# Rebalancing the output-weight low halves between two engines, and spreading the output-weight and value-page loads across the attention steps

A Trainium2 kernel in raw Bass, reviewed for correctness before it was run.

## The reference

~~~python
import numpy as np
import jax
import jax.numpy as jnp
def _softmax(x, axis=-1):
    return jax.nn.softmax(x, axis=axis)
def _gelu(x):
    return jax.nn.gelu(x, approximate=True)
def _silu(x):
    return jax.nn.silu(x)
def _sigmoid(x):
    return jax.nn.sigmoid(x)
def _layernorm(x, axis=-1, eps=1e-05):
    m = jnp.mean(x, axis=axis, keepdims=True)
    v = jnp.var(x, axis=axis, keepdims=True)
    return (x - m) / jnp.sqrt(v + eps)
def _scatter_add(tgt, idx, src, axis=0):
    return tgt.at[idx].add(src)
def _segment_sum(src, seg, n):
    return jax.ops.segment_sum(src, seg, n)
kernel_name = 'mk_cond_resid_d2_seqx_r8_8d8e6d'
def setup_inputs(seed: int=0):
    np.random.seed(seed)
    _w = jnp.asarray
    def _rec_inputs():
        import jax
        import jax.numpy as jnp
        _rk = jax.random.key(seed)
        x = -7.109e-05 + 0.9999 * jax.random.normal(jax.random.fold_in(_rk, 1), (32, 32, 512), jnp.float32)
        _lenS = 32 - jax.random.randint(jax.random.fold_in(_rk, 7), (32,), 0, max(1, 32 // 4) + 1, jnp.int32)
        _lenS2 = 32 - jax.random.randint(jax.random.fold_in(_rk, 8), (32,), 0, max(1, 32 // 4) + 1, jnp.int32)
        itok_B_0_30 = jax.random.randint(jax.random.fold_in(_rk, 11), (32,), 0, 31, jnp.int32)
        itok_Bx16_0_63 = jax.random.randint(jax.random.fold_in(_rk, 12), (32, 16), 0, 64, jnp.int32)
        itok_B_207_1644 = jax.random.randint(jax.random.fold_in(_rk, 13), (32,), 207, 1645, jnp.int32)
        return (x, itok_B_0_30, itok_Bx16_0_63, itok_B_207_1644)
    x, itok_B_0_30, itok_Bx16_0_63, itok_B_207_1644 = _rec_inputs()
    def _L0_cond_setup():
        import jax, jax.numpy as jnp
        import numpy as np
        B, C, D, T, S = (64, 32, 32, 512, 32)
        key = jax.random.key(seed)
        k1, k2, k3 = jax.random.split(key, 3)
        x = jax.random.normal(k1, (B, C, T), dtype=jnp.float32)
        subjects = jax.random.randint(k2, (B,), 0, S, dtype=jnp.int64)
        weights = jax.random.normal(k3, (S, C, D), dtype=jnp.float32) * (1.0 / np.sqrt(C))
        return {'x': x, 'subjects': subjects, 'weights': weights}
    _L0_cond_all = _L0_cond_setup()
    _L0_cond_in = {k: v for k, v in _L0_cond_all.items() if k in ('weights',)}
    del _L0_cond_all
    def _L1_cond_setup():
        import jax, jax.numpy as jnp
        import numpy as np
        B, S, HID = (4, 128, 512)
        D, HQ, HK = (128, 32, 8)
        PAGES, PSIZE, NPP = (64, 32, 16)
        THETA = 10000.0
        EPS = 1e-06
        SCALE = 1.0 / float(np.sqrt(D))
        def _rmsnorm(t, w):
            var = jnp.mean(t * t, axis=-1, keepdims=True)
            return t * jax.lax.rsqrt(var + EPS) * w
        def _rope(t, pos):
            inv_freq = 1.0 / THETA ** (jnp.arange(0, D, 2, dtype=jnp.float32) / D)
            freqs = pos[..., None].astype(jnp.float32) * inv_freq
            cos = jnp.cos(freqs)[:, :, None, :]
            sin = jnp.sin(freqs)[:, :, None, :]
            t1, t2 = (t[..., :D // 2], t[..., D // 2:])
            return jnp.concatenate([t1 * cos - t2 * sin, t2 * cos + t1 * sin], axis=-1)
        key = jax.random.key(seed)
        ks = jax.random.split(key, 10)
        x = jax.random.normal(ks[0], (B, S, HID), jnp.float32)
        Wq = jax.random.normal(ks[1], (HQ * D, HID), jnp.float32) * 0.02
        Wk = jax.random.normal(ks[2], (HK * D, HID), jnp.float32) * 0.02
        Wv = jax.random.normal(ks[3], (HK * D, HID), jnp.float32) * 0.02
        Wo = jax.random.normal(ks[4], (HID, HQ * D), jnp.float32) * 0.02
        q_norm_w = jax.random.uniform(ks[5], (D,), jnp.float32)
        k_norm_w = jax.random.uniform(ks[6], (D,), jnp.float32)
        k_cache = jax.random.normal(ks[7], (PAGES, PSIZE, HK, D), jnp.float32)
        v_cache = jax.random.normal(ks[8], (PAGES, PSIZE, HK, D), jnp.float32)
        block_table = jnp.arange(B * NPP, dtype=jnp.int32).reshape(B, NPP)
        cache_seqlens = jax.random.randint(ks[9], (B,), 0, 475).astype(jnp.int32)
        return dict(x=x, Wq=Wq, Wk=Wk, Wv=Wv, Wo=Wo, q_norm_w=q_norm_w, k_norm_w=k_norm_w, k_cache=k_cache, v_cache=v_cache, block_table=block_table, cache_seqlens=cache_seqlens)
    _L1_cond_all = _L1_cond_setup()
    _L1_cond_in = {k: v for k, v in _L1_cond_all.items() if k in ('Wq', 'Wk', 'Wv', 'Wo', 'q_norm_w', 'k_norm_w', 'k_cache', 'v_cache')}
    del _L1_cond_all
    return {'x': x, 'itok_B_0_30': itok_B_0_30, 'itok_Bx16_0_63': itok_Bx16_0_63, 'itok_B_207_1644': itok_B_207_1644, 'L0_cond_weights': _L0_cond_in['weights'], 'L1_cond_Wq': _L1_cond_in['Wq'], 'L1_cond_Wk': _L1_cond_in['Wk'], 'L1_cond_Wv': _L1_cond_in['Wv'], 'L1_cond_Wo': _L1_cond_in['Wo'], 'L1_cond_q_norm_w': _L1_cond_in['q_norm_w'], 'L1_cond_k_norm_w': _L1_cond_in['k_norm_w'], 'L1_cond_k_cache': _L1_cond_in['k_cache'], 'L1_cond_v_cache': _L1_cond_in['v_cache']}
def reference(x, itok_B_0_30, itok_Bx16_0_63, itok_B_207_1644, L0_cond_weights, L1_cond_Wq, L1_cond_Wk, L1_cond_Wv, L1_cond_Wo, L1_cond_q_norm_w, L1_cond_k_norm_w, L1_cond_k_cache, L1_cond_v_cache):
    import jax
    import jax.numpy as jnp
    def _L0_cond_ref(x, subjects, weights):
        import jax, jax.numpy as jnp
        import numpy as np
        B, C, D, T, S = (64, 32, 32, 512, 32)
        w = weights[subjects]
        return jnp.einsum('bct,bcd->bdt', x, w)
    def _L1_cond_ref(x, Wq, Wk, Wv, Wo, q_norm_w, k_norm_w, k_cache, v_cache, block_table, cache_seqlens):
        import jax, jax.numpy as jnp
        import numpy as np
        B, S, HID = (4, 128, 512)
        D, HQ, HK = (128, 32, 8)
        PAGES, PSIZE, NPP = (64, 32, 16)
        THETA = 10000.0
        EPS = 1e-06
        SCALE = 1.0 / float(np.sqrt(D))
        def _rmsnorm(t, w):
            var = jnp.mean(t * t, axis=-1, keepdims=True)
            return t * jax.lax.rsqrt(var + EPS) * w
        def _rope(t, pos):
            inv_freq = 1.0 / THETA ** (jnp.arange(0, D, 2, dtype=jnp.float32) / D)
            freqs = pos[..., None].astype(jnp.float32) * inv_freq
            cos = jnp.cos(freqs)[:, :, None, :]
            sin = jnp.sin(freqs)[:, :, None, :]
            t1, t2 = (t[..., :D // 2], t[..., D // 2:])
            return jnp.concatenate([t1 * cos - t2 * sin, t2 * cos + t1 * sin], axis=-1)
        bsz, seqlen, _ = x.shape
        q = jnp.einsum('bsd,ed->bse', x, Wq).reshape(bsz, seqlen, HQ, D)
        k = jnp.einsum('bsd,ed->bse', x, Wk).reshape(bsz, seqlen, HK, D)
        v = jnp.einsum('bsd,ed->bse', x, Wv).reshape(bsz, seqlen, HK, D)
        q = _rmsnorm(q, q_norm_w)
        k = _rmsnorm(k, k_norm_w)
        pos = cache_seqlens[:, None] + jnp.arange(seqlen)[None, :]
        q = _rope(q, pos)
        k = _rope(k, pos)
        L = NPP * PSIZE
        kc = k_cache[block_table].reshape(bsz, L, HK, D)
        vc = v_cache[block_table].reshape(bsz, L, HK, D)
        k_all = jnp.concatenate([kc, k], axis=1)
        v_all = jnp.concatenate([vc, v], axis=1)
        valid_c = jnp.arange(L)[None, :] < cache_seqlens[:, None]
        valid = jnp.concatenate([valid_c, jnp.ones((bsz, seqlen), dtype=bool)], axis=1)
        rep = HQ // HK
        k_all = jnp.repeat(k_all, rep, axis=2)
        v_all = jnp.repeat(v_all, rep, axis=2)
        scores = jnp.einsum('bqhd,bkhd->bhqk', q, k_all) * SCALE
        scores = jnp.where(valid[:, None, None, :], scores, -1e+30)
        probs = jax.nn.softmax(scores, axis=-1)
        o = jnp.einsum('bhqk,bkhd->bqhd', probs, v_all)
        o = o.reshape(bsz, seqlen, HQ * D)
        return jnp.einsum('bse,de->bsd', o, Wo)
    x = x + _L0_cond_ref(x, itok_B_0_30, L0_cond_weights)
    x = x + _L1_cond_ref(x, L1_cond_Wq, L1_cond_Wk, L1_cond_Wv, L1_cond_Wo, L1_cond_q_norm_w, L1_cond_k_norm_w, L1_cond_k_cache, L1_cond_v_cache, itok_Bx16_0_63, itok_B_207_1644)
    return x
_drawn_inputs = setup_inputs
def setup_inputs(seed=0):
    import zlib
    import numpy as np
    out = dict(_drawn_inputs(seed))
    spreads = {}
    factors = {'L1_cond_Wk': 51.442,
     'L1_cond_Wv': 63.273,
     'L1_cond_q_norm_w': 3.514,
     'L1_cond_k_norm_w': 49.187,
     'L1_cond_k_cache': 8.0,
     'L1_cond_v_cache': 8.0}
    for name, (base, spread) in spreads.items():
        noise = np.random.default_rng([zlib.crc32(name.encode()), seed]).standard_normal(out[name].shape)
        drawn = base * np.exp(spread * noise) if base else spread * noise
        out[name] = jnp.asarray(drawn.astype(out[name].dtype))
    for name, factor in factors.items():
        out[name] = (out[name] * factor).astype(out[name].dtype)
    return out
~~~

## The kernel before

This version passed the check below.

Parts that the change does not touch are left out, as marked.

~~~python
from contextlib import ExitStack
import numpy as np
import concourse.bass as bass
from concourse import mybir
F32 = mybir.dt.float32
F32R = mybir.dt.float32r
F16 = mybir.dt.float16
I32 = mybir.dt.int32
ALU = mybir.AluOpType
ACT = mybir.ActivationFunctionType
SP_ENGINE = mybir.EngineType.SP
AX_X = mybir.AxisListType.X
P = 128
B, SEQ, HID = 32, 32, 512
D, HQ, HK = 128, 32, 8
PAGES, PSIZE, NPP = 64, 32, 16
L = NPP * PSIZE
KEYS = L + SEQ
EPS = 1e-6
SCALE = 1.0 / float(np.sqrt(D))
MASKED = 1e30
HALF_D = D // 2
MASK_W = SEQ + L + SEQ
GB = P // SEQ
NG = B // GB
KC = HID // P
CH = 512
HPC = CH // D
SCALE_BITS = 14
P_SCALE = 2.0**SCALE_BITS
FLOOR_QK, FLOOR_V = 1e-12, 1e-25
BIGGEST = 1e38
SPLIT = 2 * PSIZE
BLK = HPC * SPLIT
NHALF = HK // HPC
NCH = L // P
TWO_PI = 2.0 * np.pi
# ... lines 38 to 40 left out
ROUND_MAGIC = 1.5 * 2.0**23
PI_BELOW = 3.1415925
def words(tile):
    return tile[:].bitcast(F32)
def build(nc, x, seq_idx, table, seqlens, l0_w, wq, wk, wv, wo_t, qw, kw, k_cache, v_cache,
          ident_d, key_pos_d, inv_freq_d, tok_pos_d, block_mask_d, out):
    persist = ExitStack()
    NKCH = PAGES // GB
    ROWS2 = 2 * P
    NWV = HK * D // ROWS2
    NWO = HQ // 2
    NSCAN = 2 * NKCH + NWV + NWO
    NSUM = NSCAN + NG
    NTOP = 5
    QS, KS, VS, WS = 0, 1, 2, 3
    def allocate(stack):
        def sb(name, shape, dt=F32):
            return stack.enter_context(nc.sbuf_tensor(name, shape, dt))
        def psum(name, shape):
            return stack.enter_context(nc.psum_tensor(name, shape, F32))
        return sb, psum
    def sem(name):
        return persist.enter_context(nc.semaphore(name))
    k_pages_t = nc.dram_tensor("k_pages_t", (PAGES, D, NHALF * BLK), F16).ap()
    k_new_t = nc.dram_tensor("k_new_t", (B, D, NHALF * BLK), F16).ap()
    q_t = nc.dram_tensor("q_t", (B, D, HK * BLK), F16).ap()
    v_pages = nc.dram_tensor("v_pages", (PAGES * PSIZE, HK * 2 * D), F16).ap()
    v_new = nc.dram_tensor("v_new", (B, SEQ, HK, 2 * D), F16).ap()
    x0_d = nc.dram_tensor("x0_d", (NG, P, HID), F32).ap()
    sb, _ = allocate(persist)
    ident = sb("ident", [P, P])
    page_ids = sb("page_ids", [1, B * NPP], I32)
    v_row = sb("v_row", [P, B * NCH], I32)
    bound = sb("bound", [P, 4])
    power = sb("power", [P, 4])
# ... lines 76 to 83 left out
    key_pos = sb("key_pos", [P, MASK_W])
    vn = [sb(f"vn{i}", [4 * SEQ, HK // 2, 2, 2 * D], F16) for i in range(2)]
    phase1 = ExitStack()
    sb, psum = allocate(phase1)
# ... lines 88 to 99 left out
    block_mask = sb("block_mask", [P, GB])
    page_of = sb("page_of", [P, B * NCH])
    subj_all = sb("subj_all", [P, B], I32)
    w_rows = sb("w_rows", [P, NG], I32)
# ... lines 104 to 114 left out
    NCN = 3
    c_nat = [sb(f"c_nat{i}", [P, HK * D]) for i in range(NCN)]
    c_stage = [sb(f"c_stage{i}", [P, 2 * HK * D], F16) for i in range(2)]
    x0 = sb("x0", [P, NG, HID])
    abs_sums = sb("abs_sums", [P, NSUM])
# ... lines 120 to 127 left out
    NPJ = 3
# ... lines 129 to 137 left out
    NST = 6
# ... lines 139 to 147 left out
    for i in range(2):
        kt.append(sb(f"kt{i}", [P, (NPP + 1) * NHALF * BLK], F16))
        qt.append(sb(f"qt{i}", [P, HK, BLK], F16))
    vs = [sb(f"vs{i}", [P, NCH, HK, 2, D], F16) for i in range(2)]
    mask = [sb(f"mask{i}", [P, MASK_W]) for i in range(2)]
    NPR = 6
# ... lines 154 to 157 left out
    NPT = 4
    pt_hi = [sb(f"pt_hi{i}", [P, NCH, P], F16) for i in range(NPT)]
    pt_lo = [sb(f"pt_lo{i}", [P, NCH, P], F16) for i in range(NPT)]
    ptn = [sb(f"ptn{i}", [4 * SEQ, 2, P], F16) for i in range(2)]
    wo_hi = sb("wo_hi", [P, HQ, HID], F16)
    wo_lo = sb("wo_lo", [P, HQ, HID], F16)
    ot_hi = sb("ot_hi", [P, HQ, GB, SEQ], F16)
    ot_lo = sb("ot_lo", [P, HQ, GB, SEQ], F16)
    result = [sb(f"result{i}", [P, HID]) for i in range(2)]
    NWS = 3
    wo_nat = [sb(f"wo_nat{i}", [P, HID]) for i in range(NWS)]
    y_part_sum = wo_nat[0]
    ps_s = psum("ps_s", [P, 3 * CH])
    NTB = 3
# ... lines 172 to 196 left out
    d_vn = [sem(f"d_vn{i}") for i in range(2)]
    d_wo = [sem(f"d_wo{i}") for i in range(NWS)]
    d_res = [sem(f"d_res{i}") for i in range(2)]
    d_out = [sem(f"d_out{i}") for i in range(2)]
# ... lines 201 to 206 left out
    v_rec, p_norm = sem("v_rec"), sem("p_norm")
    a_wohi, v_wolo, p_wosc, p_wolo = sem("a_wohi"), sem("v_wolo"), sem("p_wosc"), sem("p_wolo")
    a_othi, v_otlo, t_y, v_y, v_res = sem("a_othi"), sem("v_otlo"), sem("t_y"), sem("v_y"), sem("v_res")
    chunks = [("q", wq, c) for c in range(HK)] + [("k", wk, 0), ("k", wk, 1), ("v", wv, 0), ("v", wv, 1)]
    units = [(c, g) for c in range(len(chunks)) for g in range(NG)]
    NU = len(units)
    NN = NG * (HK + NHALF)
# ... lines 214 to 222 left out
    PER_UNIT = {u: [] for u in range(NU)}
# ... lines 224 to 233 left out
    k_units = [u for u in range(K0, V0) for _ in range(1 + u % 2)]
    assert len(k_units) >= NKCH * NHALF
    for n in range(NKCH * NHALF):
        PER_UNIT[k_units[n]].append(("tr", "k", n // NHALF, n % NHALF))
    for n in range(NKCH):
        PER_UNIT[V0 + n * (V1 - V0) // NKCH].append(("vc", n))
    PREFETCH = NU - 10
    for u in range(NU):
        early = [("norm", u - 1)] if 1 <= u <= NN else []
        late = [("normed", t[1]) for t in early]
        if 2 <= u <= NN + 1:
# ... lines 245 to 251 left out
        c, g = units[u]
        if c + 1 < len(chunks) and g % 2 == 0:
            tasks.append(("tr", "w", c + 1, g // 2))
        tasks += [t for t in PER_UNIT[u] if t[0] == "tr"]
# ... lines 256 to 262 left out
    for t in tasks:
        if t[0] == "post" or t[:2] == ("tr", "k") or (t[:2] == ("tr", "w") and t[2] > 0):
            kept.append(t)
            in_banks = [n for n, k in enumerate(kept) if k[0] == "tr"]
            if len(in_banks) > 2:
                dve_tasks += kept[:in_banks[0] + 1]
                kept = kept[in_banks[0] + 1:]
        elif t[0] == "norm":
            dve_tasks += [t] + kept
            kept = []
        elif t[0] in ("normed", "add", "root") or (t[0] == "proj" and t[1] < NN):
            dve_tasks.append(t)
        else:
            dve_tasks += kept + [t]
            kept = []
    dve_tasks += kept
    NHB = B * NHALF
    NP2 = B * HK
    AHEAD, BEHIND = 3, 2
    STEPS = NP2 + HPC + 4
    GSTEPS = GB * HK
    YPARTS = 4
    YHEADS = HQ // YPARTS
    NBG = GB * NHALF
    def at(i, place):
        n, rest = divmod(i - place, HPC)
        return n if rest == 0 and 0 <= n < NHB else None
    TN, TNE, OE = HPC - 1, HPC, HPC + 2
    tjobs = []
    for i in range(NP2):
        tjobs.append(("t", i))
        if at(i, TN) is not None:
            tjobs.append(("tn", at(i, TN)))
    tjob_no = {t: n for n, t in enumerate(tjobs)}
    def y_part(i):
        g, k = divmod(i - (GSTEPS + 2), GSTEPS)
        return (g, k) if 0 <= g < NG and k < YPARTS else None
    def y_out(i):
        g, rest = divmod(i - (GSTEPS + 2 + YPARTS), GSTEPS)
        return g if 0 <= g < NG and rest == 0 else None
    FIRST = (NPP // 2, NPP // 2 - 1)
    def score_cols(i):
        return (CH - SEQ * FIRST[0], CH + SEQ * (NPP + 1 - FIRST[0]))[i % 2]
    def mask_at(i):
        return SEQ * (1 - i % 2)
    def probs_of(i):
        return probs[:, (i % NPR) // 2, (i % 2) * KEYS:(i % 2 + 1) * KEYS]
    def col(tile, i):
        return tile[:, i % NPR:i % NPR + 1]
    def ot_of(tile, n):
        b, h = divmod(n, NHALF)
        hh = HQ // NHALF
        return tile[:, hh * h:hh * (h + 1), b % GB, :]
    def evacuated(eng, n):
        if n < 0:
            return
        kind, i = tjobs[n]
        if kind == "t":
            eng.wait_ge(v_tlo, i + 1)
        else:
            eng.wait_ge(v_tnlo, i + 1)
    def all_stored(eng):
        for i in range(NST):
            eng.wait_ge(d_st[i], 16 * (NU // NST))
        for i in range(2):
            eng.wait_ge(d_cst[i], 16 * NKCH)
    def k_staged(ch):
        return c_stage[ch % 2][:].rearrange("p (a h s f) -> p a h s f", a=GB, h=NHALF, s=2)
    def v_staged(ch):
        return c_stage[ch % 2][:].rearrange("p (j s d) -> p j s d", j=HK, s=2)
    with persist, nc.Block() as block:
        @block.sync
        def _(sp):
# ... lines 336 to 349 left out
            def load_w(c):
                kind, w, k = chunks[c]
                if c >= 2:
                    sp.wait_ge(t_tr, job_no[("w", c - 2, KC - 1)] + 1)
                src = w[k * CH:(k + 1) * CH, :].rearrange("(j p) h -> p j h", p=P)
                if kind == "k":
                    src = w.rearrange("(j e p) h -> e p j h", e=NHALF, p=P)[k]
                sp.dma_start(w_nat[c % 2][:], src).then_inc(d_w[c % 2], 16)
            def load_c(n):
                what, ch = passes[n]
                if what == "scan" and ch >= 2 * NKCH + NWV:
                    h0 = 2 * (ch - 2 * NKCH - NWV)
                    src = wo_t[:, h0:h0 + 2, :].rearrange("d j h -> d (j h)")
                elif what == "scan" and ch >= 2 * NKCH:
                    r0 = ROWS2 * (ch - 2 * NKCH)
                    src = wv[r0:r0 + ROWS2, :].rearrange("(p a) h -> p (a h)", a=2)
                else:
                    cache = v_cache if what == "v" or what == "scan" and ch >= NKCH else k_cache
                    ch %= NKCH
                    src = cache[GB * ch:GB * (ch + 1)].rearrange("a t h d -> (a t) (h d)")
                sp.dma_start(c_nat[n % NCN][:], src).then_inc(d_c[n % NCN], 16)
            def load_keys(b):
                s = b % 2
                if b >= 2:
                    sp.wait_ge(t_qk, HK * (b - 1))
                sp.dma_start(qt[s][:].rearrange("p j f -> p (j f)"), q_t[b]).then_inc(d_qt[s], 16)
                edge = kt[s][:].rearrange("p (a f) -> p a f", f=BLK)[:, 0:2 * NPP + 2:2 * NPP + 1, :]
                sp.dma_start(edge, k_new_t[b].rearrange("d (h f) -> d h f", h=NHALF)).then_inc(d_kt[s], 16)
                _, pages = nc.values_load_multi_w_load_instructions(
                    page_ids[0:1, b * NPP:(b + 1) * NPP], engines=[SP_ENGINE], min_val=0, max_val=PAGES - 1,
                    skip_runtime_bounds_check_because="page_ids is clamped to the pages on the vector engine")
                for pg, page in enumerate(pages):
                    to = BLK + pg * NHALF * BLK
                    sp.dma_start(kt[s][:, to:to + NHALF * BLK], k_pages_t[bass.ds(page, 1)].rearrange("a d f -> (a d) f")
                                 ).then_inc(d_kt[s], 16)
            def load_new_v(b):
                s = b % 2
                if b >= 2:
                    sp.wait_ge(t_pvn, NHALF * (b - 1))
                for j in range(4):
                    sp.dma_start(vn[s][SEQ * j:SEQ * (j + 1), :, j % 2],
                                 v_new[b].rearrange("t (m j) f -> j t m f", j=2)[j % 2]).then_inc(d_vn[s], 16)
            load_w(0)
            load_x(1)
            sp.wait_ge(d_gath, 16 * NG)
            load_w(1)
            sp.dma_start(key_pos[:], key_pos_d.to_broadcast((P, MASK_W))).then_inc(d_const2, 16)
            for n in range(NCN):
                load_c(n)
            for t in tasks:
                if t == ("proj", PREFETCH):
                    for i in range(NST):
                        sp.wait_ge(d_st[i], 16 * len(range(i, NN, NST)))
                    for i in range(2):
                        sp.wait_ge(d_cst[i], 16 * NKCH // 2)
                    sp.wait_ge(v_rope, 4)
                    sp.wait_ge(v_vrow, 1)
                    load_keys(0)
                if t[:2] == ("tr", "k") and t[3] == NHALF - 1:
                    ch = t[2]
                    sp.wait_ge(v_trlo, job_no[t[1:]] + 1)
# ... lines 411 to 426 left out
                if t[0] == "proj":
                    c, g = units[t[1]]
                    if g == 0 and c + 2 < len(chunks):
                        load_w(c + 2)
                if t[0] == "proj" and t[1] >= NN:
                    u = t[1]
                    c, g = units[u]
                    sp.wait_ge(v_proj, u + 1)
                    k = HPC * chunks[c][2]
                    sp.dma_start(v_new[GB * g:GB * (g + 1), :, k:k + HPC].rearrange("b t j f -> (b t) (j f)"),
                                 stage[u % NST][:]).then_inc(d_st[u % NST], 16)
                if t[0] == "post":
                    u = t[1]
                    c, g = units[u]
                    kind, _, k = chunks[c]
                    sp.wait_ge(v_rtlo, u + 1)
                    at_k = k if kind == "q" else NHALF - 1 - k
                    dst = (q_t if kind == "q" else k_new_t)[GB * g:GB * (g + 1), :, at_k * BLK:(at_k + 1) * BLK]
                    sp.dma_start(dst.rearrange("b d f -> d b f"), stage[u % NST][:].rearrange("p (b f) -> p b f", b=GB)
                                 ).then_inc(d_st[u % NST], 16)
            def load_wo(n):
                if n >= NWS:
                    sp.wait_ge(a_wohi, n - NWS + 1)
                    if (n - NWS) % 2 == 0:
                        sp.wait_ge(v_wolo, (n - NWS) // 2 + 1)
                    else:
                        sp.wait_ge(p_wolo, (n - NWS) // 2 + 1)
                sp.dma_start(wo_nat[n % NWS][:], wo_t[:, n, :]).then_inc(d_wo[n % NWS], 16)
            def load_residual(g):
                if g >= 2:
                    sp.wait_ge(d_out[g % 2], 16 * (g // 2))
                sp.dma_start(result[g % 2][:], x0_d[g]).then_inc(d_res[g % 2], 16)
            def store_out(g):
                sp.wait_ge(v_res, g + 1)
                sp.dma_start(out[GB * g:GB * (g + 1)].rearrange("b s t -> (b s) t"), result[g % 2][:]
                             ).then_inc(d_out[g % 2], 16)
            all_stored(sp)
            sp.wait_ge(p_zero, 2)
            sp.wait_ge(d_x0, 16)
            load_new_v(0)
            for n in range(NWS):
                load_wo(n)
            for b in range(B):
                if b + 1 < B:
                    load_keys(b + 1)
                    load_new_v(b + 1)
                if b < GB:
                    for n in range(NWS + HK * b, min(NWS + HK * (b + 1), HQ)):
                        load_wo(n)
                g, rest = divmod(b - 2, GB)
                if rest == 0:
                    if g >= 1:
                        store_out(g - 1)
                    load_residual(g)
            store_out(NG - 1)
            for i in range(2):
                sp.wait_ge(d_out[i], 16 * NG // 2)
        @block.gpsimd
        def _(pool):
            pool.wait_ge(v_rows, GB)
            for g in range(NG):
                pool.indirect_dma_start(w_gath[:, g, :], None, l0_w.rearrange("s c d -> (s c) d"),
                                        bass.IndirectOffsetOnAxis(ap=w_rows[:, g:g + 1], axis=0)
                                        ).then_inc(d_gath, 16)
            for i in range(2):
                pool.memset(vn[i][:], 0.0).then_inc(p_zero, 1)
            for t in tasks:
                if t[0] != "normed":
                    continue
                u = t[1]
                c, g = units[u]
                kind = chunks[c][0]
                pool.wait_ge(v_rope, 2 if kind == "q" else 4)
                pool.wait_ge(v_proj, u + 1)
                if u >= 2:
                    pool.wait_ge(v_roped, u - 1)
                s = u % 2
                a_tab = rope_a[kind][:, g:g + 1, :].to_broadcast((P, HPC, D))
                pool.tensor_tensor(rot_a[s][:], normed[s][:], a_tab, ALU.mult)
                for h in range(2):
                    b_tab = rope_b[kind][:, g:g + 1, h * HALF_D:(h + 1) * HALF_D].to_broadcast((P, HPC, HALF_D))
                    last = pool.tensor_tensor(rot_b[s][:, :, h * HALF_D:(h + 1) * HALF_D],
                                              normed[s][:, :, (1 - h) * HALF_D:(2 - h) * HALF_D], b_tab, ALU.mult)
                last.then_inc(p_rot, 1)
            def load_v(b):
                if b >= 2:
                    pool.wait_ge(t_pv, HK * (b - 1))
                for c in range(NCH):
                    pool.indirect_dma_start(vs[b % 2][:, c].rearrange("p j s d -> p (j s d)"), None, v_pages,
                                            bass.IndirectOffsetOnAxis(
                                                ap=v_row[:, b * NCH + c:b * NCH + c + 1], axis=0)
                                            ).then_inc(d_vs[b % 2], 16)
            for i in range(2):
                pool.wait_ge(d_cst[i], 16 * NKCH)
            pool.wait_ge(t_proj, NU)
            pool.wait_ge(v_rtlo, NN)
            load_v(0)
            def norm(i):
                pool.wait_ge(v_rec, i + 1)
                pool.tensor_scalar(probs_of(i), probs_of(i), col(recip, i), 1.0, ALU.mult, ALU.mult).then_inc(p_norm, 1)
            def wo_low(n):
                pool.wait_ge(a_wohi, n + 1)
                pool.tensor_scalar(wo_nat[n % NWS][:], wo_nat[n % NWS][:], scale[:, WS:WS + 1], 1.0, ALU.mult, ALU.mult
                                   ).then_inc(p_wosc, 1)
                pool.wait_ge(p_wosc, n // 2 + 1)
                pool.tensor_tensor(wo_lo[:, n, :], wo_nat[n % NWS][:], wo_hi[:, n, :], ALU.subtract).then_inc(p_wolo, 1)
            norm(0)
            norm(1)
            pool.wait_ge(d_kt[1], 16 * (NPP + 1))
            load_v(1)
            for i in range(NP2):
                if i + 2 < NP2:
                    norm(i + 2)
                if i < HQ and i % 2 == 1:
                    wo_low(i)
                b, rest = divmod(i - 2, HK)
                if rest == 0 and 2 <= b + 1 < B:
                    load_v(b + 1)
        @block.scalar
        def _(act):
            act.wait_ge(v_ang, 1)
            act.activation(sin_t[:], red_a[:], ACT.Sin)
            act.activation(cos_t[:], red_b[:], ACT.Sin).then_inc(a_sin, 1)
            act.wait_ge(d_const, 16 * 5)
            for i, w in enumerate((norm_q, norm_k)):
                act.activation(squares[i][:, 0, :], w[:], ACT.Abs, accum_out=norm_sums[:, i:i + 1]).then_inc(a_nsum, 1)
            for t in tasks:
                if t[0] == "tr":
                    n = job_no[t[1:]]
                    act.wait_ge(t_tr, n + 1)
                    src = ps_tr[n % 2][:]
                    if t[1] == "x":
                        act.activation(squares[t[2] % 2][:].rearrange("p h d -> p (h d)"), x0[:, t[2], :], ACT.Abs,
                                       accum_out=abs_sums[:, NSCAN + t[2]:NSCAN + t[2] + 1]).then_inc(a_xsum, 1)
                        act.activation(x0t_hi[:, :, t[2] * P:(t[2] + 1) * P],
                                       src.rearrange("p (k t) -> p k t", k=KC), ACT.Copy).then_inc(a_trhi, 1)
                    elif t[1] == "w":
                        if t[2] >= 2:
                            act.wait_ge(t_proj, NG * (t[2] - 1))
                        act.activation(wt_hi[t[2] % 2][:, t[3], :], src, ACT.Copy).then_inc(a_trhi, 1)
                    else:
                        act.wait_ge(v_scale, 2)
                        if t[2] >= 2:
# ... lines 570 to 577 left out
                elif t[0] == "vc":
# ... lines 579 to 581 left out
                    act.wait_ge(d_cst[ch % 2], 16 * ((NKCH + ch) // 2))
                    act.activation(v_staged(ch)[:, :, 0, :], c_nat[n % NCN][:].rearrange("p (j d) -> p j d", j=HK),
                                   ACT.Copy, scale=scale[:, VS:VS + 1]).then_inc(a_vchi, 1)
                elif t[0] == "proj":
                    u = t[1]
                    act.wait_ge(t_proj, u + 1)
                    if u >= NN:
                        act.wait_ge(d_st[u % NST], 16 * (u // NST))
                        act.activation(stage[u % NST][:].rearrange("p (j s d) -> p j s d", j=HPC, s=2)[:, :, 0, :],
                                       ps_proj[u % NPJ][:].rearrange("p (j d) -> p j d", j=HPC),
                                       ACT.Copy, scale=scale[:, VS:VS + 1]).then_inc(a_proj, 1)
                    else:
                        if u == 0:
                            act.wait_ge(a_xsum, NG)
# ... lines 596 to 630 left out
            def ot_hi_of(n):
                act.wait_ge(t_pvn, n + 1)
                g, first = divmod(n, NBG)
                if first == 0 and g >= 1:
                    act.wait_ge(t_y, g)
                act.activation(ot_of(ot_hi, n), ps_o[n % 2][:].rearrange("p (h t) -> p h t", t=SEQ), ACT.Copy,
                               scale=1.0 / P_SCALE).then_inc(a_othi, 1)
            def wo_high(n):
                act.wait_ge(d_wo[n % NWS], 16 * (n // NWS + 1))
                act.activation(wo_hi[:, n, :], wo_nat[n % NWS][:], ACT.Copy, scale=scale[:, WS:WS + 1]
                               ).then_inc(a_wohi, 1)
            for i in range(AHEAD):
                exp(i)
            for i in range(STEPS):
                if at(i, OE) is not None:
                    ot_hi_of(at(i, OE))
                if at(i, TNE) is not None:
                    tn_hi(at(i, TNE))
                if i < NP2:
                    t_hi(i)
                if i + AHEAD < NP2:
                    exp(i + AHEAD)
                if i < HQ:
                    wo_high(i)
        @block.vector
        def _(dve):
# ... lines 657 to 683 left out
            link(dve.tensor_tensor(red_b[:], angle[:], turns[:], ALU.subtract))
            link(dve.tensor_scalar(red_b[:], red_b[:], PI_BELOW, -PI_BELOW, ALU.min, ALU.max))
            dve.tensor_scalar(red_a[:], red_a[:], PI_BELOW, -PI_BELOW, ALU.min, ALU.max).then_inc(v_ang, 1)
            dve.wait_ge(d_const, 16 * 5)
            link(dve.tensor_scalar(page_f[:], table_all[:], 0.0, float(PAGES - 1), ALU.max, ALU.min))
            dve.tensor_copy(page_ids[:], page_f[0:1, :])
            for a in range(GB):
# ... lines 691 to 696 left out
            def set_scale(cols, floor):
                link(dve.tensor_scalar(bound[:, cols], bound[:, cols], floor, BIGGEST, ALU.max, ALU.min))
                link(dve.tensor_scalar(power[:, cols].bitcast(I32), bound[:, cols].bitcast(I32), 0x7F800000, None,
                                       ALU.bitwise_and))
                link(dve.tensor_scalar(scale[:, cols].bitcast(I32), power[:, cols].bitcast(I32), -1.0,
                                       float((254 + SCALE_BITS) << 23), ALU.mult, ALU.add))
                return dve.tensor_scalar(unscale[:, cols], power[:, cols], 2.0**-SCALE_BITS, None, ALU.mult)
            def half(t, h):
                return t[:, h * HALF_D:(h + 1) * HALF_D].rearrange("p (a f) -> p a f", a=1
                                                                  ).to_broadcast((P, NG, HALF_D))
            def rope_tables(kind, w, h):
# ... lines 708 to 738 left out
            for t in dve_tasks:
# ... lines 740 to 751 left out
                elif t[0] == "tr":
# ... lines 753 to 759 left out
                    elif t[1] == "w":
                        dve.tensor_tensor(wt_lo[t[2] % 2][:, t[3], :], src, wt_hi[t[2] % 2][:, t[3], :],
                                          ALU.subtract).then_inc(v_trlo, 1)
                    else:
                        ks = k_staged(t[2])[:, :, t[3]]
                        dve.scalar_tensor_tensor(ks[:, :, 1], src.rearrange("p (a f) -> p a f", a=GB),
                                                 scale[:, KS:KS + 1], ks[:, :, 0], ALU.mult, ALU.subtract
                                                 ).then_inc(v_trlo, 1)
                elif t[0] == "vc":
                    ch = t[1]
                    dve.wait_ge(a_vchi, ch + 1)
                    src = c_nat[pass_no["v", ch] % NCN][:].rearrange("p (j d) -> p j d", j=HK)
                    dve.scalar_tensor_tensor(v_staged(ch)[:, :, 1, :], src, scale[:, VS:VS + 1], v_staged(ch)[:, :, 0, :],
                                             ALU.mult, ALU.subtract).then_inc(v_vclo, 1)
# ... lines 774 to 788 left out
                elif t[0] == "scales":
# ... lines 790 to 802 left out
                    link(dve.tensor_scalar(mask_val[:], scale[:, KS:KS + 1], scale[:, QS:QS + 1], BIGGEST / MASKED,
                                           ALU.mult, ALU.min))
                    link(dve.tensor_scalar(mask_val[:], mask_val[:], MASKED, None, ALU.mult))
                    link(dve.tensor_scalar(norm_k[:], norm_k[:], float(np.sqrt(D)), scale[:, KS:KS + 1],
# ... lines 807 to 848 left out
            def masked_max(i):
# ... lines 850 to 854 left out
                dve.tensor_tensor_reduce(out=probs_of(i), in0=ps_s[:, score_cols(i):score_cols(i) + KEYS],
                                         in1=mask[(i // HK) % 2][:, mask_at(i):mask_at(i) + KEYS],
                                         scale=s_unscale[:, 0:1], scalar=3.0e38,
                                         op0=ALU.add, op1=ALU.min,
                                         accum_out=col(neg_max, i)).then_inc(v_max, 1)
            def reciprocal(i):
# ... lines 861 to 879 left out
            def wo_low(n):
                dve.wait_ge(a_wohi, n + 1)
                dve.scalar_tensor_tensor(wo_lo[:, n, :], wo_nat[n % NWS][:], scale[:, WS:WS + 1], wo_hi[:, n, :],
                                         ALU.mult, ALU.subtract).then_inc(v_wolo, 1)
            def add_residual(g):
                dve.wait_ge(t_y, g + 1)
# ... lines 886 to 894 left out
                masked_max(i)
                if i < 2:
                    reciprocal(i)
            for i in range(STEPS):
                if y_out(i) is not None:
                    add_residual(y_out(i))
                if at(i, OE) is not None:
                    ot_lo_of(at(i, OE))
                if at(i, TNE) is not None:
                    tn_lo(at(i, TNE))
                if i + 2 < NP2:
                    reciprocal(i + 2)
                if i + AHEAD < NP2:
                    if (i + AHEAD) % HK == 0:
                        make_mask((i + AHEAD) // HK)
                    masked_max(i + AHEAD)
                if i < NP2:
                    t_lo(i)
                if i < HQ and i % 2 == 0:
                    wo_low(i)
        @block.tensor
        def _(pe):
            def products(ps, pairs, first=True, last=True):
                for n, (a, b) in enumerate(pairs):
                    ins = pe.matmul(ps, a, b, start=first and n == 0, stop=last and n == len(pairs) - 1)
                return ins
            pe.wait_ge(d_const, 16 * 5)
            for t in tasks:
                if t[0] == "l0":
                    g = t[1]
                    pe.wait_ge(d_x, 32)
                    pe.wait_ge(v_diag, 1)
                    if g >= NPJ:
                        pe.wait_ge(v_x0, g - NPJ + 1)
                    pe.matmul(ps_proj[g % NPJ][:], w_diag[:, g].rearrange("p a d -> p (a d)"), x0[:, g, :],
                              start=True, stop=True).then_inc(t_l0, 1)
                elif t[0] == "tr":
# ... lines 932 to 937 left out
                    elif t[1] == "w":
                        pe.wait_ge(d_w[t[2] % 2], 16 * (t[2] // 2 + 1))
                        srcs = [w_nat[t[2] % 2][:, j, t[3] * P:(t[3] + 1) * P] for j in range(HPC)]
                    else:
                        k = pass_no["k", t[2]]
                        pe.wait_ge(d_c[k % NCN], 16 * (k // NCN + 1))
# ... lines 944 to 951 left out
                elif t[0] == "proj":
                    u = t[1]
                    c, g = units[u]
                    if u < NPJ:
                        pe.wait_ge(v_x0, NG)
                    else:
                        pe.wait_ge(v_proj, u - NPJ + 1)
                    pe.wait_ge(v_trlo, job_no[("w", c, KC - 1)] + 1)
# ... lines 960 to 981 left out
            def scores(i):
                b, jj = divmod(i, HK)
                s = b % 2
                if jj == 0:
# ... lines 986 to 1002 left out
            def transpose_p(i):
                pe.wait_ge(p_norm, i + 1)
                evacuated(pe, tjob_no["t", i] - NTB)
                for c in range(NCH):
                    ins = pe.transpose(ps_t[tjob_no["t", i] % NTB][:, c * P:(c + 1) * P],
                                       probs_of(i)[:, SEQ * (i % 2) + c * P:SEQ * (i % 2) + (c + 1) * P], ident[:])
# ... lines 1009 to 1015 left out
            def weigh(i):
                b, j = divmod(i, HK)
                n, jl = divmod(i, HPC)
                if j == 0:
                    pe.wait_ge(d_vs[b % 2], 16 * NCH * (b // 2 + 1))
                if jl == 0 and n >= 2:
                    pe.wait_ge(v_otlo, n - 1)
                    if n % NBG == 1:
                        pe.wait_ge(v_y, n // NBG)
                pe.wait_ge(v_tlo, i + 1)
                for c in range(NCH):
                    v = vs[b % 2][:, c, j]
                    for k, (p, part) in enumerate(((pt_hi, 0), (pt_lo, 0), (pt_hi, 1))):
                        ins = pe.matmul(ps_o[n % 2][:, jl * P:(jl + 1) * P], v[:, part, :], p[i % NPT][:, c, :],
                                        start=jl == 0 and c == 0 and k == 0, stop=False, skip_group_check=True)
                ins.then_inc(t_pv, 1)
            def weigh_new(n):
                b, h = divmod(n, NHALF)
                if h == 0:
                    pe.wait_ge(d_vn[b % 2], 64 * (b // 2 + 1))
                pe.wait_ge(v_tnlo, n + 1)
                for m in range(2):
                    for e in range(2):
                        v = vn[b % 2][:, 2 * h + m, e]
                        jl = 2 * m + e
                        for rows, part in ((4 * SEQ, 0), (2 * SEQ, 1)):
                            ins = pe.matmul(ps_o[n % 2][:, jl * P:(jl + 1) * P], v[0:rows, part * D:(part + 1) * D],
                                            ptn[n % 2][0:rows, m, :], start=False, stop=m == 1 and e == 1 and part == 1,
                                            skip_group_check=True)
                ins.then_inc(t_pvn, 1)
            def project_out(g, k):
                if g == 0:
                    pe.wait_ge(v_wolo, (YHEADS * (k + 1)) // 2)
                    pe.wait_ge(p_wolo, (YHEADS * (k + 1)) // 2)
                if k == 0:
                    pe.wait_ge(v_otlo, NBG * (g + 1))
                for h in range(YHEADS * k, YHEADS * (k + 1)):
                    hi, lo = (o[:, h].rearrange("p b t -> p (b t)") for o in (ot_hi, ot_lo))
                    ins = products(ps_y[:], [(hi, wo_hi[:, h, :]), (hi, wo_lo[:, h, :]), (lo, wo_hi[:, h, :])],
                                   first=h == 0, last=h == HQ - 1)
                if k == YPARTS - 1:
                    ins.then_inc(t_y, 1)
            for i in range(AHEAD):
                scores(i)
            for i in range(STEPS):
                if i < NP2:
                    transpose_p(i)
                if at(i, TN) is not None:
                    transpose_new(at(i, TN))
                if i + AHEAD < NP2:
                    scores(i + AHEAD)
                if BEHIND <= i < NP2 + BEHIND:
                    weigh(i - BEHIND)
                if at(i, HPC - 1 + BEHIND) is not None:
                    weigh_new(at(i, HPC - 1 + BEHIND))
                if y_part(i) is not None:
                    project_out(*y_part(i))
_INS = ["x", "itok_B_0_30", "itok_Bx16_0_63", "itok_B_207_1644", "L0_cond_weights", "L1_cond_Wq", "L1_cond_Wk",
        "L1_cond_Wv", "L1_cond_Wo", "L1_cond_q_norm_w", "L1_cond_k_norm_w", "L1_cond_k_cache", "L1_cond_v_cache"]
def constants():
    theta = np.float32(10000.0)
    inv_freq = np.float32(1) / np.power(theta, np.arange(0, D, 2, dtype=np.float32) / np.float32(D))
    part = np.arange(P)
    return {
        "ident": np.eye(P, dtype=np.float32),
        "key_pos": np.pad(np.arange(L, dtype=np.float32), SEQ, constant_values=-1.0)[None, :],
# ... lines 1082 to 1085 left out
def kernel(**inputs):
# ... lines 1087 to 1091 left out
    for name, a in given:
        if name == "L1_cond_Wo":
            a = np.ascontiguousarray(a.reshape(HID, HQ, D).transpose(2, 1, 0))
        arrays[f"in_{name}"] = a
        args.append(nc.dram_tensor(f"in_{name}", a.shape, mybir.dt.from_np(a.dtype), kind="ExternalInput").ap())
    out = nc.dram_tensor("out_0", (B, SEQ, HID), F32, kind="ExternalOutput").ap()
    build(nc, *args, out)
    r = run_bass_kernel_spmd(nc, [arrays], core_ids=[0])
    return r.results[0]["out_0"]
~~~

## The change

The change gives GpSimd one output-weight piece in four instead of every second one, so that its per-step normalisation of the probabilities is held up less; VectorE takes the other three. Two helpers, `on_pool` and `by_pool`, define the split, and all related waits are derived from them. The loads of the output-weight pieces are interleaved with the key-page loads of the next batch, one piece after every second page, so that the weights arrive steadily instead of in a burst. The four value gathers of a batch are likewise spread over four steps through `V_SLOTS`.

~~~diff
--- before.py
+++ after.py
@@ -308,8 +308,12 @@
     def probs_of(i):
         return probs[:, (i % NPR) // 2, (i % 2) * KEYS:(i % 2 + 1) * KEYS]
     def col(tile, i):
         return tile[:, i % NPR:i % NPR + 1]
+    def on_pool(n):
+        return n % 4 == 3
+    def by_pool(n):
+        return n // 4
     def ot_of(tile, n):
         b, h = divmod(n, NHALF)
         hh = HQ // NHALF
         return tile[:, hh * h:hh * (h + 1), b % GB, :]
@@ -367,9 +371,9 @@
                     cache = v_cache if what == "v" or what == "scan" and ch >= NKCH else k_cache
                     ch %= NKCH
                     src = cache[GB * ch:GB * (ch + 1)].rearrange("a t h d -> (a t) (h d)")
                 sp.dma_start(c_nat[n % NCN][:], src).then_inc(d_c[n % NCN], 16)
-            def load_keys(b):
+            def load_keys(b, between=()):
                 s = b % 2
                 if b >= 2:
                     sp.wait_ge(t_qk, HK * (b - 1))
                 sp.dma_start(qt[s][:].rearrange("p j f -> p (j f)"), q_t[b]).then_inc(d_qt[s], 16)
@@ -381,8 +385,10 @@
                 for pg, page in enumerate(pages):
                     to = BLK + pg * NHALF * BLK
                     sp.dma_start(kt[s][:, to:to + NHALF * BLK], k_pages_t[bass.ds(page, 1)].rearrange("a d f -> (a d) f")
                                  ).then_inc(d_kt[s], 16)
+                    if pg % 2 == 1 and pg // 2 < len(between):
+                        load_wo(between[pg // 2])
             def load_new_v(b):
                 s = b % 2
                 if b >= 2:
                     sp.wait_ge(t_pvn, NHALF * (b - 1))
@@ -444,14 +450,15 @@
                     dst = (q_t if kind == "q" else k_new_t)[GB * g:GB * (g + 1), :, at_k * BLK:(at_k + 1) * BLK]
                     sp.dma_start(dst.rearrange("b d f -> d b f"), stage[u % NST][:].rearrange("p (b f) -> p b f", b=GB)
                                  ).then_inc(d_st[u % NST], 16)
             def load_wo(n):
-                if n >= NWS:
-                    sp.wait_ge(a_wohi, n - NWS + 1)
-                    if (n - NWS) % 2 == 0:
-                        sp.wait_ge(v_wolo, (n - NWS) // 2 + 1)
+                before = n - NWS
+                if before >= 0:
+                    sp.wait_ge(a_wohi, before + 1)
+                    if on_pool(before):
+                        sp.wait_ge(p_wolo, by_pool(before + 1))
                     else:
-                        sp.wait_ge(p_wolo, (n - NWS) // 2 + 1)
+                        sp.wait_ge(v_wolo, before + 1 - by_pool(before + 1))
                 sp.dma_start(wo_nat[n % NWS][:], wo_t[:, n, :]).then_inc(d_wo[n % NWS], 16)
             def load_residual(g):
                 if g >= 2:
                     sp.wait_ge(d_out[g % 2], 16 * (g // 2))
@@ -467,13 +474,11 @@
             for n in range(NWS):
                 load_wo(n)
             for b in range(B):
                 if b + 1 < B:
-                    load_keys(b + 1)
+                    pieces = range(NWS + HK * b, min(NWS + HK * (b + 1), HQ)) if b < GB else ()
+                    load_keys(b + 1, pieces)
                     load_new_v(b + 1)
-                if b < GB:
-                    for n in range(NWS + HK * b, min(NWS + HK * (b + 1), HQ)):
-                        load_wo(n)
                 g, rest = divmod(b - 2, GB)
                 if rest == 0:
                     if g >= 1:
                         store_out(g - 1)
@@ -507,42 +512,43 @@
                     b_tab = rope_b[kind][:, g:g + 1, h * HALF_D:(h + 1) * HALF_D].to_broadcast((P, HPC, HALF_D))
                     last = pool.tensor_tensor(rot_b[s][:, :, h * HALF_D:(h + 1) * HALF_D],
                                               normed[s][:, :, (1 - h) * HALF_D:(2 - h) * HALF_D], b_tab, ALU.mult)
                 last.then_inc(p_rot, 1)
-            def load_v(b):
+            V_SLOTS = (0, 2, 3, 5)
+            def load_v(b, *chunks):
                 if b >= 2:
                     pool.wait_ge(t_pv, HK * (b - 1))
-                for c in range(NCH):
+                for c in chunks:
                     pool.indirect_dma_start(vs[b % 2][:, c].rearrange("p j s d -> p (j s d)"), None, v_pages,
                                             bass.IndirectOffsetOnAxis(
                                                 ap=v_row[:, b * NCH + c:b * NCH + c + 1], axis=0)
                                             ).then_inc(d_vs[b % 2], 16)
             for i in range(2):
                 pool.wait_ge(d_cst[i], 16 * NKCH)
             pool.wait_ge(t_proj, NU)
             pool.wait_ge(v_rtlo, NN)
-            load_v(0)
+            load_v(0, *range(NCH))
             def norm(i):
                 pool.wait_ge(v_rec, i + 1)
                 pool.tensor_scalar(probs_of(i), probs_of(i), col(recip, i), 1.0, ALU.mult, ALU.mult).then_inc(p_norm, 1)
             def wo_low(n):
                 pool.wait_ge(a_wohi, n + 1)
                 pool.tensor_scalar(wo_nat[n % NWS][:], wo_nat[n % NWS][:], scale[:, WS:WS + 1], 1.0, ALU.mult, ALU.mult
                                    ).then_inc(p_wosc, 1)
-                pool.wait_ge(p_wosc, n // 2 + 1)
+                pool.wait_ge(p_wosc, by_pool(n + 1))
                 pool.tensor_tensor(wo_lo[:, n, :], wo_nat[n % NWS][:], wo_hi[:, n, :], ALU.subtract).then_inc(p_wolo, 1)
             norm(0)
             norm(1)
             pool.wait_ge(d_kt[1], 16 * (NPP + 1))
-            load_v(1)
+            load_v(1, *range(NCH))
             for i in range(NP2):
                 if i + 2 < NP2:
                     norm(i + 2)
-                if i < HQ and i % 2 == 1:
+                if i < HQ and on_pool(i):
                     wo_low(i)
                 b, rest = divmod(i - 2, HK)
-                if rest == 0 and 2 <= b + 1 < B:
-                    load_v(b + 1)
+                if rest in V_SLOTS and 2 <= b + 1 < B:
+                    load_v(b + 1, V_SLOTS.index(rest))
         @block.scalar
         def _(act):
             act.wait_ge(v_ang, 1)
             act.activation(sin_t[:], red_a[:], ACT.Sin)
@@ -909,9 +915,9 @@
                         make_mask((i + AHEAD) // HK)
                     masked_max(i + AHEAD)
                 if i < NP2:
                     t_lo(i)
-                if i < HQ and i % 2 == 0:
+                if i < HQ and not on_pool(i):
                     wo_low(i)
         @block.tensor
         def _(pe):
             def products(ps, pairs, first=True, last=True):
@@ -1044,10 +1050,10 @@
                                             skip_group_check=True)
                 ins.then_inc(t_pvn, 1)
             def project_out(g, k):
                 if g == 0:
-                    pe.wait_ge(v_wolo, (YHEADS * (k + 1)) // 2)
-                    pe.wait_ge(p_wolo, (YHEADS * (k + 1)) // 2)
+                    pe.wait_ge(v_wolo, YHEADS * (k + 1) - by_pool(YHEADS * (k + 1)))
+                    pe.wait_ge(p_wolo, by_pool(YHEADS * (k + 1)))
                 if k == 0:
                     pe.wait_ge(v_otlo, NBG * (g + 1))
                 for h in range(YHEADS * k, YHEADS * (k + 1)):
                     hi, lo = (o[:, h].rearrange("p b t -> p (b t)") for o in (ot_hi, ot_lo))
~~~

## The check

The check is the build for the chip, then a run in the instruction-level simulator with its race detector on. The run must end, and the outputs must be finite and agree with the reference within bounds. The ways it can end:

A. it passes
B. a data race: two accesses to the same memory (SBUF, PSUM or DRAM) that nothing orders, a PSUM bank conflict among them
C. a semaphore race: a wait that different increments can meet, or an increment or clear that is not ordered with a wait and can change what the wait sees
D. deadlock or hang: instructions wait on each other for ever, whether the build finds the cycle, the simulator stops, or the run times out
E. NaN or inf turns up in an output or on the way
F. wrong values: finite, but they differ from the reference by more than the check allows
G. a read of memory that was never written or still holds another tile's data, or an access out of bounds
H. the build refuses the kernel: no space, an operand or instruction that the hardware rules do not allow, or a check of the builder such as low-precision accumulation
I. the chip stops the program with an error

## The review, before the run

**Split counts.** `by_pool(n) = n // 4` is the number of pieces below `n` with `n % 4 == 3`. In `load_wo`, `before = 3` waits for `p_wolo >= 1`. `before = 4` waits for `v_wolo >= 5 - 1 = 4`, which covers pieces 0, 1, 2 and 4. In `project_out`, `k = 0` waits for `v_wolo >= 6` and `p_wolo >= 2`, and `k = 3` waits for 24 and 8. These match the increments. `pool.wait_ge(p_wosc, by_pool(n + 1))` gives 1 at piece 3 and 8 at piece 31, which is right.

**`wo_nat` reuse.** Piece `n` overwrites piece `n - 3`. It waits for both the high half (`a_wohi`) and the low half of that piece, so every reader is covered.

**Value gathers.** `V_SLOTS` has four entries for `NCH = 4`, so `d_vs` still gains 64 per batch and `weigh` waits for the full count. Each slot repeats the wait `t_pv >= HK * (b - 1)`. Slot 5 of batch `b + 1` is issued at pool step `8b + 7`, and PE needs it at step `8b + 10`. The last gather falls at `i = 247`, below 256. Safe.

**Indices.** For `b = 0` the pieces are 3..10, eight of them, placed after pages 1, 3, ..., 15. For `b = 3` they are 27..31. All 32 are loaded once, in order.

**SP program order.** This is the place that deserves the least trust. `load_wo` contains waits on compute, and it now stands between the page DMAs of `load_keys(b + 1)`. Previously all 17 key DMAs of a batch were issued before any `load_wo` of that trip.

For batch 1, GpSimd runs `norm(0)`, `norm(1)`, then `pool.wait_ge(d_kt[1], 16 * (NPP + 1))`. That needs 272, meaning the edge load and all sixteen pages. Only afterwards does its loop begin with `norm(2)`.

SP issues pages 0 and 1, then `load_wo(3)`, which needs piece 0. Step 0 needs `norm(0)`, so this clears. After page 3, `load_wo(4)` needs piece 1, and `norm(1)` suffices. After page 5, `load_wo(5)` has `before = 2` and waits for `a_wohi >= 3` and `v_wolo >= 3`.

- ACT reaches `wo_high(2)` only after `t_hi(2)`, and DVE reaches `wo_low(2)` only after `t_lo(2)`.
- Both consume the transpose of probabilities 2. The wait bodies of these helpers are not shown, but they read what `transpose_p(2)` writes.
- `transpose_p(2)` has `pe.wait_ge(p_norm, i + 1)`, which is 3 here.
- The third `p_norm` increment comes from `norm(2)`, behind the GpSimd wait for 272.
- `d_kt[1]` can reach only 16 * 7 = 112, from the edge and pages 0..5, because pages 6..15 stand behind `load_wo(5)` on SP.

The cycle closes: SP waits on ACT and DVE, they wait on PE, PE on GpSimd, and GpSimd on SP. No instruction outside `load_keys` on SP increments `d_kt[1]`.

Removing the GpSimd wait would not be enough. `load_wo(8)` after page 11 needs piece 5. On DVE that comes after `masked_max(8)`, and on ACT after `exp(8)`. Item 8 is the first of batch 1 and needs that batch's keys, while pages 12..15 are still unissued. Batch 2 has the same shape at `load_wo(16)`: piece 13 follows `masked_max(16)`.

**Earlier failures.** Nothing before step 2 changes an address, a shape or a dtype. The loads of pieces 3 and 4 are ordered by exact counts, so no race shows before the stall. Numerics are close to the old version: the fused DVE form and the two-step GpSimd form already coexisted.

Chances: A 2%, B 2%, C 1%, D 93%, E 0%, F 1%, G 0%, H 1%, I 0%.

Forecast: D

## The result

The version deadlocked.

~~~text
DeadlockException: Deadlock detected!
simulate(): machine quiescent with 39 timeline(s) still parked — deadlock:
  core 0 I-10934: parked on SemWait { wait: SyncWait { sync_type: semaphore, id: 166, ant_name: Some("t_qk"), wait_mode: sem_ge_imm, wait_value: Some(6), wait_reg: None }, receive_overhead_ns: 7 }
  core 0 I-10936: parked on DeviceAcquire { device: Engine { engine: DVE, component: WAIT_STAGE }, role: OTHER, parts: DeviceParts { mask: 65535, mode: 0 } }
  core 0 I-10938: parked on DeviceAcquire { device: Engine { engine: DVE, component: WAIT_STAGE }, role: OTHER, parts: DeviceParts { mask: 65535, mode: 0 } }
  core 0 I-10940: parked on DeviceAcquire { device: Engine { engine: DVE, component: WAIT_STAGE }, role: OTHER, parts: DeviceParts { mask: 65535, mode: 0 } }
  core 0 I-10943: parked on DeviceAcquire { device: Engine { engine: DVE, component: WAIT_STAGE }, role: OTHER, parts: DeviceParts { mask: 65535, mode: 0 } }
  core 0 I-15914: parked on DeviceAcquire { device: Engine { engine: PE, component: WAIT_STAGE }, role: OTHER, parts: DeviceParts { mask: 65535, mode: 0 } }
  core 0 I-15914: parked on SemWait { wait: SyncWait { sync_type: semaphore, id: 180, ant_name: Some("p_norm"), wait_mode: sem_ge_imm, wait_value: Some(3), wait_reg: None }, receive_overhead_ns: 29 }
  core 0 I-15915: parked on DeviceAcquire { device: Engine { engine: PE, component: WAIT_STAGE }, role: OTHER, parts: DeviceParts { mask: 65535, mode: 0 } }
  core 0 I-15916: parked on DeviceAcquire { device: Engine { engine: PE, component: WAIT_STAGE }, role: OTHER, parts: DeviceParts { mask: 65535, mode: 0 } }
  core 0 I-15917: parked on DeviceAcquire { device: Engine { engine: PE, component: WAIT_STAGE }, role: OTHER, parts: DeviceParts { mask: 65535, mode: 0 } }
  core 0 I-15919: parked on DeviceAcquire { device: Engine { engine: PE, component: WAIT_STAGE }, role: OTHER, parts: DeviceParts { mask: 65535, mode: 0 } }
  core 0 I-15920: parked on DeviceAcquire { device: Engine { engine: PE, component: WAIT_STAGE }, role: OTHER, parts: DeviceParts { mask: 65535, mode: 0 } }
  core 0 I-15921: parked on DeviceAcquire { device: Engine { engine: PE, component: WAIT_STAGE }, role: OTHER, parts: DeviceParts { mask: 65535, mode: 0 } }
  core 0 I-15923: parked on DeviceAcquire { device: Engine { engine: PE, component: WAIT_STAGE }, role: OTHER, parts: DeviceParts { mask: 65535, mode: 0 } }
  core 0 I-25056: parked on DeviceAcquire { device: Engine { engine: DVE, component: WAIT_STAGE }, role: OTHER, parts: DeviceParts 
~~~

## The repair

A later version passed the same check. Against the failing version:

~~~diff
--- before.py
+++ after.py
@@ -380,20 +380,20 @@
                 edge = kt[s][:].rearrange("p (a f) -> p a f", f=BLK)[:, 0:2 * NPP + 2:2 * NPP + 1, :]
                 sp.dma_start(edge, k_new_t[b].rearrange("d (h f) -> d h f", h=NHALF)).then_inc(d_kt[s], 16)
                 _, pages = nc.values_load_multi_w_load_instructions(
                     page_ids[0:1, b * NPP:(b + 1) * NPP], engines=[SP_ENGINE], min_val=0, max_val=PAGES - 1,
                     skip_runtime_bounds_check_because="page_ids is clamped to the pages on the vector engine")
                 for pg, page in enumerate(pages):
                     to = BLK + pg * NHALF * BLK
                     sp.dma_start(kt[s][:, to:to + NHALF * BLK], k_pages_t[bass.ds(page, 1)].rearrange("a d f -> (a d) f")
                                  ).then_inc(d_kt[s], 16)
-                    if pg % 2 == 1 and pg // 2 < len(between):
-                        load_wo(between[pg // 2])
+                    if pg % 3 == 2 and pg // 3 < len(between):
+                        load_wo(between[pg // 3])
             def load_new_v(b):
                 s = b % 2
                 if b >= 2:
                     sp.wait_ge(t_pvn, NHALF * (b - 1))
                 for j in range(4):
                     sp.dma_start(vn[s][SEQ * j:SEQ * (j + 1), :, j % 2],
                                  v_new[b].rearrange("t (m j) f -> j t m f", j=2)[j % 2]).then_inc(d_vn[s], 16)
             load_w(0)
             load_x(1)
@@ -469,21 +469,23 @@
                              ).then_inc(d_out[g % 2], 16)
             all_stored(sp)
             sp.wait_ge(p_zero, 2)
             sp.wait_ge(d_x0, 16)
             load_new_v(0)
             for n in range(NWS):
                 load_wo(n)
             for b in range(B):
                 if b + 1 < B:
-                    pieces = range(NWS + HK * b, min(NWS + HK * (b + 1), HQ)) if b < GB else ()
+                    pieces = range(max(NWS, HK * b - 1), min(HK * (b + 1) - 1, HQ))
                     load_keys(b + 1, pieces)
                     load_new_v(b + 1)
+                    for n in pieces[NPP // 3:]:
+                        load_wo(n)
                 g, rest = divmod(b - 2, GB)
                 if rest == 0:
                     if g >= 1:
                         store_out(g - 1)
                     load_residual(g)
             store_out(NG - 1)
             for i in range(2):
                 sp.wait_ge(d_out[i], 16 * NG // 2)
         @block.gpsimd
@@ -532,19 +534,19 @@
                 pool.tensor_scalar(probs_of(i), probs_of(i), col(recip, i), 1.0, ALU.mult, ALU.mult).then_inc(p_norm, 1)
             def wo_low(n):
                 pool.wait_ge(a_wohi, n + 1)
                 pool.tensor_scalar(wo_nat[n % NWS][:], wo_nat[n % NWS][:], scale[:, WS:WS + 1], 1.0, ALU.mult, ALU.mult
                                    ).then_inc(p_wosc, 1)
                 pool.wait_ge(p_wosc, by_pool(n + 1))
                 pool.tensor_tensor(wo_lo[:, n, :], wo_nat[n % NWS][:], wo_hi[:, n, :], ALU.subtract).then_inc(p_wolo, 1)
             norm(0)
             norm(1)
-            pool.wait_ge(d_kt[1], 16 * (NPP + 1))
+            pool.wait_ge(d_vn[0], 64)
             load_v(1, *range(NCH))
             for i in range(NP2):
                 if i + 2 < NP2:
                     norm(i + 2)
                 if i < HQ and on_pool(i):
                     wo_low(i)
                 b, rest = divmod(i - 2, HK)
                 if rest in V_SLOTS and 2 <= b + 1 < B:
                     load_v(b + 1, V_SLOTS.index(rest))
~~~

## Which parts matter

Each of these was run through the same check:

- only the part of the repair at lines 389 to 390 (from `if pg % 2 == 1 and pg // 2 < len(between):`) of the failing version: deadlocked, as before
- only the part of the repair at lines 478 to 481 (from `pieces = range(NWS + HK * b, min(NWS + HK * (b + 1), HQ)) if b < GB el`) of the failing version: deadlocked, as before
- only the part of the repair at lines 541 to 541 (from `pool.wait_ge(d_kt[1], 16 * (NPP + 1))`) of the failing version: deadlocked, as before
- the repair without its part at lines 389 to 390 (from `if pg % 2 == 1 and pg // 2 < len(between):`) of the failing version: failed with a data race ("RaceCondition: Single-core race (core 0) / WRITE(wo_nat0) without proper synchronization with prior op READ(wo_nat0) which is DVE instruction #913, but this WRITE is only synchronized with DVE instructions through #906. The current op is SDMA packets on HWDGE queue of SP (qSPDynamicHW) engines 0,1,2,3,4,5,6,7,8,9,10,11,12,13,14,15 (#318 on engine 0). / Prior Instruction I-11075 : DVE TensorScalarPtr wait:S[a_wohi]>=13 out=[dt.float16@wo_lo_set+6144:[[16384, 128], [1, 512]]] in=[dt.float32@wo_nat0_set:[[512, 128], [1, 512]], dt.float32@scale_set+3:[[4, 12")
- the repair without its part at lines 478 to 481 (from `pieces = range(NWS + HK * b, min(NWS + HK * (b + 1), HQ)) if b < GB el`) of the failing version: deadlocked, as before
- the repair without its part at lines 541 to 541 (from `pool.wait_ge(d_kt[1], 16 * (NPP + 1))`) of the failing version: deadlocked, as before

## Why

**The fault.** The change put `load_wo(between[pg // 2])` inside the page loop of `load_keys`. `load_wo` waits for compute on ACT, VectorE or GpSimd, and SP runs in program order. While it waits, the remaining page DMAs of the batch are not issued. Before the change, all of a batch's key DMAs were issued before any `load_wo` of that trip.

**First cycle, with SP in `load_keys(1, pieces)`, pieces 3..10:**

- SP has issued the edge load and pages 0..5, so `d_kt[1]` can reach 16 * 7 = 112. Next comes `load_wo(5)`, where `before = 2`. It waits for `a_wohi >= 3` and `v_wolo >= 3`. Pages 6..15 stand behind it.
- GpSimd has run `norm(0)` and `norm(1)`. It stands at `pool.wait_ge(d_kt[1], 16 * (NPP + 1))`, which is 272. `norm(2)` is the first work of the loop after it.
- PE at step 2 starts with `transpose_p(2)`, which waits for `p_norm >= 3`. That increment belongs to `norm(2)`. This is the `p_norm` wait of 3 in the message. `scores(5)` stands behind it.
- VectorE at step 2 has `masked_max(5)`, then `t_lo(2)`, then `wo_low(2)`. The message shows a wait for `t_qk` at 6, followed by entries queued at the DVE wait stage. That fits `masked_max(5)` waiting for `scores(5)`, although that wait line is left out. `wo_low(2)` would give the third `v_wolo`.
- On ACT, `wo_high(2)`, which gives the third `a_wohi`, comes after `t_hi(2)` and `exp(5)`.

So SP waits for VectorE and ACT, VectorE waits for PE, PE for GpSimd, and GpSimd for SP. The SP and GpSimd waits do not appear in the part of the message shown. They come from the code.

**Second cycle.** With only line 541 repaired the kernel still deadlocked. By count, `load_wo(8)` after page 11 has `before = 5`. On VectorE `wo_low(5)` follows `masked_max(8)`, the first item of batch 1, and pages 12..15 of that batch are not issued.

**The repair.** Line 541 now waits for `d_vn[0]` at 64. `load_new_v(0)` supplies that, and SP issues it before any `load_wo`. This removes the first cycle. Without it the rest of the repair deadlocked: `load_wo(5)` then follows page 8, with `d_kt[1]` at 160.

Against the second cycle, by count, the shifted range in lines 478 to 481 is enough; the run without 389 to 390 keeps that range and ended in a race, not in a deadlock. In the full repair at most five pieces go between pages, the rest after `load_new_v`. For `b = 0` pieces 3..6 all go between pages. For `b >= 1` the last interleaved piece needs step `8b` at the latest, whose `masked_max(8b + 3)` belongs to a batch whose keys are all issued.

The two parts are also tied by the count five:

- Without 389 to 390, up to eight pieces go between pages and the tail loads `pieces[5:]` again. The reported read has `a_wohi` at 13 and offset 6144 = 12 * 512, so it is piece 12. The second `load_wo(12)` waits only for piece 9. That race comes from the half-applied repair, not from the failing version.
- Without 478 to 481, pieces 8..10 are never loaded. `wo_high(8)` wants a third load into slot 2, while `load_wo(11)` waits for `a_wohi >= 9`.

The repair cures the cycles; it does not hide them. The split by `on_pool`, its derived counts and `V_SLOTS` are untouched and stay in the passing version.

**Not settled.** No run has the wider spacing and the tail loop without the shifted range. By count, line 541, the spacing of three and the tail loop would suffice with the old range (not run). Why GpSimd waited for the keys at all is not shown.

## On a chip

The chip would hang as well: the cycle is made of ordinary semaphore waits in in-order instruction streams, and no timing can satisfy them. This rests on the code, and on the Trainium skill's "Debugging Trainium Hangs", which lists an unsatisfiable set of semaphore waits as a cause of kernel hangs.

## The review in hindsight

The review was right, and the deciding step was to put each engine's instructions in program order around the new call: "pages 6..15 stand behind `load_wo(5)` on SP". With 112 against 272 it closed the loop through `p_norm` at 3, which the tool message shows.

It also foresaw that "Removing the GpSimd wait would not be enough". The run with only line 541 repaired deadlocked, which bears this out.

One detail can be sharpened. The review ties VectorE to PE through `t_lo(2)` and the transpose of probabilities 2, which is a true dependency but not the first one VectorE meets. In the VectorE loop, `masked_max(i + AHEAD)` stands before `t_lo(i)`, and on PE `scores(i + AHEAD)` stands after `transpose_p(i)`. So VectorE stops earlier, at `masked_max(5)`, which fits the `t_qk` wait of 6. The loop bodies as printed show this order. The edge from VectorE to PE, and so the cycle, is unchanged.

## What to carry to other kernels

When a load that waits on compute is moved between other loads of one issuing engine, every later load in that stream inherits the wait. For each such wait, find the last step that must finish, and check that this step needs none of the loads still behind it, including through a third engine that waits for the whole set. Breaking one cycle may leave another a few loads later, so repeat the count for every inserted load. If a list is divided between an interleaved part and a tail, check that both use the same dividing count, or items may be loaded twice or never.
